# A change to a kernel

A Trainium2 kernel in raw Bass. Each change is traced through the code before it is run; then its result is given, and at the end why.

## The inputs

The reference program's inputs, by name, type and shape:

~~~text
x: float32 [2, 256, 512]
ctx_4096: float32 [2, 512, 512]
L0_attn_norm_w: float32 [512]
L0_attn_in_proj_w: float32 [18560, 512]
L0_attn_conv_w: float32 [10240, 4]
L0_attn_conv_b: float32 [10240]
L0_attn_dt_bias: float32 [128]
L0_attn_A_log: float32 [128]
L0_attn_Dp: float32 [128]
L0_attn_gnorm_w: float32 [8192]
L0_attn_out_proj_w: float32 [512, 8192]
L0_xattn_Wq: float32 [512, 512]
L0_xattn_Wk: float32 [512, 128]
L0_xattn_Wv: float32 [512, 128]
L0_xattn_Wo: float32 [512, 512]
L0_ffn_gate_w: float32 [513, 3]
L0_ffn_gate_b: float32 [3]
L0_ffn_w1: float32 [3, 512, 512]
L0_ffn_b1: float32 [3, 512]
L0_ffn_w2: float32 [3, 512, 512]
L0_ffn_b2: float32 [3, 512]
~~~

## The kernel

This version passes the check below. Parts that the changes do not touch are left out, as marked.

~~~python
from contextlib import ExitStack
import concourse.bass as bass
from concourse import mybir
ALU = mybir.AluOpType
ACT = mybir.ActivationFunctionType
AX = mybir.AxisListType
F32 = mybir.dt.float32
BF16 = mybir.dt.bfloat16
F32R = mybir.dt.float32r
P = 128
NB, SEQ, D = 2, 256, 512
T = NB * SEQ
TT = T // P
KD = D // P
HEADS, HD, GROUPS, NST = 128, 64, 8, 128
DIN = HEADS * HD
TILES = DIN // P
U = TILES // GROUPS
HG = HEADS // GROUPS
# ... lines 20 to 22 left out
EB = SEQ
CS = 512
# ... lines 25 to 29 left out
NE = 3
VIS = int(SEQ * 0.3)
SEL_B = 35
RING = 3
# ... lines 34 to 41 stand in the diff
    def tile(self, k):
        u = self.s - k
        if u >= 0:
            return (self.g, u) if self.new and u < U else None
        u += SLOTS
        return (self.before, u) if self.before is not None and u < U else None
WR = 3
def decoder_program(nc, A):
    with ExitStack() as ctx:
        x_acc = ctx.enter_context(nc.sbuf_tensor("x_acc", [P, TT, D], F32))
        early = EarlyInputs(nc, ctx)
# ... lines 53 to 58 left out
        at = 0
# ... lines 60 to 65 left out
def ssm_block(nc, A, x_acc, early):
    acs_rows = nc.dram_tensor("acs_rows", [HEADS, T], F32).ap()
    exp_acs = nc.dram_tensor("exp_acs", [HEADS, NB, P], F32).ap()
    with ExitStack() as ctx:
        def sb(name, shape, dt=F32):
            return ctx.enter_context(nc.sbuf_tensor(name, shape, dt))
        def sem(name):
            return ctx.enter_context(nc.semaphore(name))
        def bank(name):
            return ctx.enter_context(nc.psum_tensor(name, [P, 512], F32))
        proj_ps = [bank("proj_ps0"), bank("proj_ps1")]
        tr_ps = bank("tr_ps")
        y_ps = bank("y_ps")
        out_ps = [bank("out_ps%d" % t) for t in range(TT)]
        ident = sb("ident", [P, P])
        causal = sb("causal", [P, P])
        ones = sb("ones", [P, P])
        norm_w = sb("norm_w", [P, KD])
        conv_w = sb("conv_w", [P, TILES + 2 * GROUPS, KC])
        conv_b = sb("conv_b", [P, TILES + 2 * GROUPS])
        d_skip = sb("d_skip", [P, TILES])
        gnorm = sb("gnorm", [P, TILES])
        dt_bias = sb("dt_bias", [P, 1])
# ... lines 89 to 91 left out
        dt_tok = sb("dt_tok", [P, TT, HEADS])
        acs_tok = sb("acs_tok", [P, TT, HEADS])
        dtd_tok = sb("dtd_tok", [P, NB, HEADS])
# ... lines 95 to 103 left out
        cb = sb("cb", [P, T])
        cb_off = sb("cb_off", [P, NB, P])
        m_mat = sb("m_mat", [P, HG, T])
        conv_acc = sb("conv_acc", [P, 2, T])
        hid = sb("hid", [P, 2, T])
        gate = sb("gate", [P, 2, T])
# ... lines 110 to 117 left out
        rstd_g = sb("rstd_g", [P, TT])
        minus_half = sb("minus_half", [P, 8])
        ss = sb("ss", [P, TT])
        rs = sb("rs", [P, TT])
        lead = sb("lead", [P, 8])
        lead_act = sb("lead_act", [P, 2])
        bn6 = sb("bn6", [P, TT, 6])
        mv = sb("mv", [P, TT, 2])
        a_neg = sb("a_neg", [P, 1])
        a_exp = sb("a_exp", [P, 1])
        x_norm = m_mat[:, 0:4, :]
        dt_u = m_mat[:, 4, :]
        dt_abs = m_mat[:, 5, :]
        dt_e = m_mat[:, 6, :]
        dt_den = m_mat[:, 7, :]
        dt_z = m_mat[:, 8, :]
        dt_z2 = m_mat[:, 9, :]
        dt_s = m_mat[:, 10, :]
        dtT = m_mat[:, 11, :]
        acs = m_mat[:, 12, :]
        decT = m_mat[:, 14, 0:NB * P]
        eT = m_mat[:, 14, NB * P:2 * NB * P]
        aT = m_mat[:, 15, :]
        sq_junk = y_tmp[:, 0, :]
# ... lines 142 to 148 stand in the diff
        e_loaded = [sem(f"e_loaded{i}") for i in range(2)]; off_mat_done = sem("off_mat_done"); wo_loaded = [sem(f"wo_loaded{i}") for i in range(2)]
        scratch_out = sem("scratch_out");
        act_step = sem("act_step"); vec_step = sem("vec_step"); pool_step = sem("pool_step")
        pe_step = sem("pe_step")
        proj_ready = sem("proj_ready"); exp_done = sem("exp_done")
        tap_done = sem("tap_done"); conv_step = sem("conv_step"); conv_done = sem("conv_done")
        hid_ready = sem("hid_ready"); gate_done = sem("gate_done")
        tr_ready = sem("tr_ready"); hc_done = sem("hc_done"); hcd_done = sem("hcd_done")
        cb_ready = sem("cb_ready"); cb_done = sem("cb_done"); m_done = sem("m_done")
        y_ready = sem("y_ready"); within_done = sem("within_done")
        y_hi_done = sem("y_hi_done"); y_lo_done = sem("y_lo_done"); gated = sem("gated"); sq_done = sem("sq_done")
        squared = sem("squared"); wo_hi_done = sem("wo_hi_done"); wo_lo_done = sem("wo_lo_done"); ss_ready = sem("ss_ready"); ms_done = sem("ms_done")
# ... lines 161 to 173 stand in the diff
            sp.dma_start(w_dt, A["w_dt"]).then_inc(s_wdt, 16)
            def load_w(g, j):
                sp.dma_start(w_raw[:, j % WR], A["w_main"][bass.ds(g * PAIRS + j, 1)].rearrange(
                    "a p j k o -> (a p) j k o")).then_inc(w_loaded[j % WR], 16)
            def load_rows(g, u):
                sp.dma_start(m_mat[:, 2 * u:2 * u + 2, :],
                             acs_rows[bass.ds(g * HG + 2 * u, 2)].unsqueeze(0).to_broadcast([P, 2, T])
                             ).then_inc(row_loaded[u], 16)
            def load_e(g, u):
                src = exp_acs[bass.ds(g * HG + 2 * u, 2)]
                sp.dma_start(off_mat[:, u % 2], src.unsqueeze(0).to_broadcast([P, 2, NB, P])
                             ).then_inc(e_loaded[u % 2], 16)
# ... lines 186 to 188 left out
            for j in range(WR):
                load_w(0, j)
            for dst, src in ((conv_w, "conv_w"), (conv_b, "conv_b"), (d_skip, "d_skip"),
                             (gnorm, "gnorm")):
                sp.dma_start(dst[:], A[src]).then_inc(s_chan, 16)
# ... lines 194 to 210 stand in the diff
                load_w(g, j)
            def refill_wo(g, q):
                sp.wait_ge(wo_lo_done, U * g + 2 * (q - 2) + 2)
                load_wo(g, q)
# ... lines 215 to 220 left out
            def slot(at, last=False):
                s, g = at.s, at.g
                if at.tile(3):
                    refill_tile(*at.tile(3), last)
                if s + 4 < PAIRS:
                    refill_w(g, s + 4)
                elif not last:
                    refill_w(g + 1, s + 4 - PAIRS)
                if s in (4, 6):
                    refill_wo(g, s // 2)
                elif s == 8 and not last:
# ... lines 232 to 238 stand in the diff
                for s in range(3, SLOTS):
                    slot(Slot(s, g))
                for s in range(3):
                    slot(Slot(s, g + 1, g))
            for name, dst in (("wk", early.wk), ("ctxT", early.ctxT), ("wv", early.wv), ("wq", early.wq)):
                sp.dma_start(dst, A[name]).then_inc(early.loaded, 16)
            for s in range(3, SLOTS):
                slot(Slot(s, GROUPS - 1), True)
            sp.wait_ge(vec_step, V["ln"])
        @block.gpsimd
        def _(pool):
            nc.gpsimd.memset(minus_half[:], -0.5).then_inc(pool_step, 1)
            pool.wait_ge(pool_step, 1)
            pool.wait_ge(vec_step, V["ms"])
# ... lines 253 to 279 left out
            def slot(at):
                if at.tile(3):
                    gated_y(*at.tile(3))
                if at.tile(2):
                    off_matrix(*at.tile(2))
                if at.tile(3):
                    low_y(*at.tile(3))
                    add_sq(*at.tile(3))
                if at.s == 2 and at.before is not None:
                    pool.wait_ge(ms_done, at.before + 1 + 1)
                    nc.gpsimd.tensor_tensor(rstd_g[:], mean_sq[:], minus_half[:, 0:TT], ALU.pow
                                            ).then_inc(rstd_ready, 1)
# ... lines 292 to 298 left out
            for s in range(CUT, SLOTS):
                slot(Slot(s, GROUPS - 1))
            for s in range(CUT):
                slot(Slot(s, GROUPS, GROUPS - 1, False))
            pool.wait_ge(vec_step, V["var"])
# ... lines 304 to 331 stand in the diff
            def split_hi(g, n):
                j = n // 2
                act.wait_ge(w_loaded[j % WR], 16 * (PAIRS // WR * g + j // WR + 1))
# ... lines 335 to 344 stand in the diff
            def tap_c(g):
# ... lines 346 to 361 stand in the diff
                if u >= 2:
                    act.wait_ge(out_step, (U - 1) * g + u - 1)
                nc.scalar.activation(wo_hi[:, u % 2, :], wo_raw[:, u // 2 % 2, u % 2, :], ACT.Copy,
                                     scale=gnorm[:, bass.ds(g * U + u, 1)]).then_inc(wo_hi_done, 1)
            def high_y(g, u):
# ... lines 367 to 369 left out
                nc.scalar.copy(y_hi[:, u % 2, :], y_tmp[:, u % 2, :]).then_inc(y_hi_done, 1)
            def square(g, u):
                act.wait_ge(gated, U * g + u + 1)
                act.wait_ge(sq_done, U * g + u + 1)
                nc.scalar.activation(sq[:], y_tmp[:, u % 2, :], ACT.Square).then_inc(squared, 1)
            def magnitudes(g, u):
# ... lines 376 to 393 stand in the diff
                    tap_b(g)
                elif one:
                    tap_hid(*one)
                if at.new and not (last and 2 * s + 3 >= HV):
                    split_hi(g, 2 * s + 3)
                if at.new and s == 1:
                    silu_bc(g, 1)
                if three:
# ... lines 402 to 419 stand in the diff
                if three:
                    square(*three)
# ... lines 422 to 444 stand in the diff
                for s in range(CUT):
                    slot(Slot(s, g + 1, g))
            for s in range(CUT, SLOTS):
# ... lines 448 to 451 left out
        def _(dve):
            n = [0]
            def step(ins, name=None, wait=True):
                n[0] += 1
                ins.then_inc(vec_step, 1)
                if name:
                    assert V[name] == n[0], (name, n[0])
# ... lines 459 to 506 stand in the diff
                                        ).then_inc(h_low, 1)
            def split_lo(g, n):
                dve.wait_ge(w_hi_done, HV * g + n + 1)
                nc.vector.tensor_tensor(w_lo[:, n % WR].rearrange("p k o -> p (k o)"),
# ... lines 511 to 519 stand in the diff
                        acc[:, :, k:], src[:, :, :SEQ - k], conv_w[:, col, KC - 1 - k], acc[:, :, k:],
# ... lines 521 to 535 stand in the diff
                    hc[:, u % 2].rearrange("p c (h d) -> p c h d", h=2),
                    tr_ps[:].rearrange("p (c h d) -> p c h d", c=TT, h=2),
                    dt_tok[:, :, bass.ds(g * HG + 2 * u, 2)].unsqueeze(3).to_broadcast([P, TT, 2, HD]),
                    ALU.mult).then_inc(hc_done, 1)
                nc.vector.tensor_tensor(
                    hcd[:, u % 2].rearrange("p b (h d) -> p b h d", h=2),
                    tr_ps[:].rearrange("p (c h d) -> p c h d", c=TT, h=2)[:, 0:TT:2],
                    dtd_tok[:, :, bass.ds(g * HG + 2 * u, 2)].unsqueeze(3).to_broadcast([P, NB, 2, HD]),
                    ALU.mult).then_inc(hcd_done, 1)
            def mix_head(g, h):
                dve.wait_ge(exp_done, U * g + h // 2 + 1)
                nc.vector.tensor_tensor(m_mat[:, h, :], m_mat[:, h, :], cb[:], ALU.mult).then_inc(m_done, 1)
            def within(g, u):
                dve.wait_ge(y_ready, U * g + u + 1)
                if u >= 2:
                    dve.wait_ge(y_lo_done, U * g + u - 1 + 1)
                    dve.wait_ge(squared, U * g + u - 1)
                nc.vector.scalar_tensor_tensor(y_tmp[:, u % 2, :], hid[:, u % 2, :],
                                               d_skip[:, bass.ds(g * U + u, 1)], y_ps[:], ALU.mult, ALU.add
                                               ).then_inc(within_done, 1)
            def low_wo(g, u):
                dve.wait_ge(wo_hi_done, U * g + u + 1)
                nc.vector.scalar_tensor_tensor(wo_lo[:, u % 2, :], wo_raw[:, u // 2 % 2, u % 2, :],
                                               gnorm[:, bass.ds(g * U + u, 1)], wo_hi[:, u % 2, :].bitcast(F32),
# ... lines 560 to 569 stand in the diff
                                        y_ps[:].rearrange("p (c t) -> p c t", c=TT),
                                        causal[:].unsqueeze(1).to_broadcast([P, TT, P]), ALU.mult
                                        ).then_inc(cb_done, 1)
            def off_terms(g):
                dve.wait_ge(cb_ready, 2 * g + 2)
                nc.vector.tensor_copy(cb_off[:], tr_ps[:, NB * P:2 * NB * P].rearrange("p (b t) -> p b t", b=NB)
                                      ).then_inc(cb_done, 1)
            def mean(g, new):
# ... lines 578 to 581 left out
                nc.vector.tensor_scalar(mean_sq[:], tr_ps[:, 0:TT], 1.0 / GCH, EPS, ALU.mult, ALU.add
                                        ).then_inc(ms_done, 1)
# ... lines 584 to 590 left out
            def slot(at, last=False):
# ... lines 592 to 621 left out
                if at.new and s in ODD_AT:
                    if s < CUT:
                        odd_dif(g, ODD_AT[s])
                    elif not last:
# ... lines 626 to 638 stand in the diff
                for s in range(CUT):
                    slot(Slot(s, g + 1, g))
            for s in range(CUT, SLOTS):
# ... lines 642 to 644 left out
            dve.wait_ge(out_added, TT * (GROUPS + 1))
            for t in range(TT):
                step(nc.vector.bn_stats(bn6[:, t, :], x_acc[:, t, :]), wait=t == TT - 1)
            for t in range(TT):
                step(nc.vector.bn_aggr(mv[:, t, :], bn6[:, t, :]), wait=t == TT - 1)
            step(nc.vector.tensor_scalar(ss[:], mv[:, :, 1], EPS, None, ALU.add), "var")
            dve.wait_ge(pool_step, 3)
            for t in range(TT):
                step(nc.vector.tensor_scalar(x_acc[:, t, :], x_acc[:, t, :], mv[:, t, 0:1], rs[:, t:t + 1],
                                             ALU.subtract, ALU.mult), "ln" if t == TT - 1 else None, wait=False)
        @block.tensor
        def _(pe):
# ... lines 657 to 709 stand in the diff
                    pe.wait_ge(within_done, U * before + U)
                for c in range(TT):
# ... lines 712 to 719 stand in the diff
                                           start=True, stop=True)
                ins.then_inc(cb_ready, 1)
            def transposes(g, u, before):
                if u:
# ... lines 724 to 730 stand in the diff
                pe.wait_ge(hid_ready, (U + 2) * g + 3 + u + 1)
                for c in range(TT):
                    cols = slice(c * P, (c + 1) * P)
                    ins = nc.tensor.transpose(tr_ps[:, cols], hid[:, u % 2, cols], ident[:])
                ins.then_inc(tr_ready, 1)
            def within(g, u):
                if u == 0:
                    pe.wait_ge(cb_done, 2 * g + 1)
# ... lines 739 to 741 left out
                pe.wait_ge(m_done, HG * g + 2 * u + 2)
                pe.wait_ge(off_mat_done, U * g + u + 1)
                pe.wait_ge(hcd_done, U * g + u + 1)
                for c in range(TT):
                    cols = slice(c * P, (c + 1) * P)
# ... lines 747 to 777 left out
            def slot(at):
                s, g = at.s, at.g
                if at.new:
                    project(g, 2 * s)
                if s == 2 and at.before is not None:
                    sums(at.before, at.new)
                if at.new and s == 2:
                    off_products(g)
                if at.new:
                    project(g, 2 * s + 1)
                if s == 3 and at.before is not None:
                    out_proj(at.before, U - 1)
                elif s != 2 and at.tile(4):
# ... lines 791 to 802 stand in the diff
                for s in range(CUT):
                    slot(Slot(s, g + 1, g))
            for s in range(CUT, SLOTS):
# ... lines 806 to 808 left out
def attention_ffn_block(nc, A, x_acc, early):
# ... lines 810 to 813 left out
    with ExitStack() as ctx:
        def sb(name, shape, dt=F32):
            return ctx.enter_context(nc.sbuf_tensor(name, shape, dt))
        def sem(name):
            return ctx.enter_context(nc.semaphore(name))
# ... lines 819 to 824 left out
        ident = sb("ident2", [P, P])
# ... lines 826 to 837 left out
        first = sb("first", [P, P])
# ... lines 839 to 859 left out
        var = sb("varb", [P, TT])
        rs = sb("rsb", [P, TT])
        minus_half = sb("minus_halfb", [P, 8])
        lead = sb("leadb", [P, 8])
# ... lines 864 to 874 left out
        coef = sb("coef", [P, TT, NE])
# ... lines 876 to 980 left out
        def _(act):
# ... lines 982 to 998 left out
            def exps(kv, n):
                act.wait_ge(sc_ready, 8 * kv + n + 1)
                nc.scalar.activation(probs[:, n % 2, :], sc_ps[n % 2][:].rearrange("p a k -> p (a k)"), ACT.Exp
                                     ).then_inc(probs_done, 1)
# ... lines 1003 to 1033 left out
        def _(dve):
# ... lines 1035 to 1043 left out
            for b in range(NB):
                cols = slice(b * CS, (b + 1) * CS)
# ... lines 1046 to 1191 left out
        def _(pe):
# ... lines 1193 to 1363 left out
            ins.then_inc(sel_ready, 1)
            pe.wait_ge(w2_in, 16)
            pe.wait_ge(chain, SEL_B)
            down(0)
# ... lines 1368 to 1375 stand in the diff
    import numpy as np
    import concourse.bacc as bacc
    from concourse.bass_utils import run_bass_kernel_spmd
# ... lines 1379 to 1393 left out
    parts["w_dt"] = weight_tiles(wi[2 * DIN + 2 * GROUPS * NST:])[0]
# ... lines 1395 to 1435 left out
~~~

## The check

Each version is built for the chip and then run in the instruction-level simulator with its race detector on. The run must end, and the outputs must be finite and agree with the reference within bounds. A version can fail by a data race, a semaphore race, a deadlock, NaN or inf, wrong values, a read of memory that it has not written, or a refusal by the build. The simulator fills memory that was never written with NaN and refuses most reads of bytes that still belong to an earlier tile.

## Change 1, to the kernel above

~~~diff
--- before.py
+++ after.py
@@ -34,8 +34,9 @@
 PAIRS = U + 1
 SLOTS = PAIRS
 CUT = 4
+LOG1P = (2.000000007681759, 0.6666632164138134, 0.400245952306249, 0.2796515774527401, 0.28157778365472114)
 ODD_AT = {4: 0, 5: 1, 6: 2, 7: 3, 8: 4, 0: 5, 1: 6, 2: 7}
-ABS_AT = {5: 0, 6: 1, 7: 2, 8: 3, 0: 4, 1: 5, 2: 6, 3: 7}
+ABS_AT = {5: (0,), 6: (1,), 7: (2,), 8: (3,), 1: (4, 5), 2: (6,), 3: (7,)}
 class Slot:
     def __init__(self, s, g, before=None, new=True):
         self.s, self.g, self.before, self.new = s, g, before, new
@@ -142,7 +143,7 @@
         w_dt = gate[:, 0, :].rearrange("p (k o) -> p k o", k=KD)
         hT = [conv_acc[:, 0, :], conv_acc[:, 1, :], hid[:, 0, :], hid[:, 1, :]]
         x_tok = wo_raw[:].rearrange("p a b d -> p (a b) d")
-        h_split = sem("h_split"); h_low = sem("h_low"); s_const = sem("s_const"); s_chan = sem("s_chan"); s_x = sem("s_x"); s_wdt = sem("s_wdt")
+        h_split = sem("h_split"); h_low = sem("h_low"); s_const = sem("s_const"); s_chan = sem("s_chan"); s_x = [sem(f"s_x{t}") for t in range(TT)]; s_wdt = sem("s_wdt")
         w_loaded = [sem(f"w_loaded{i}") for i in range(WR)]
         w_hi_done = sem("w_hi_done"); w_lo_done = sem("w_lo_done")
         row_loaded = [sem(f"row_loaded{u}") for u in range(U)]; dif_odd = sem("dif_odd"); abs_done = sem("abs_done")
@@ -161,13 +162,15 @@
         rstd_ready = sem("rstd_ready"); out_step = sem("out_step"); out_ready = sem("out_ready"); out_added = sem("out_added")
         block = ctx.enter_context(nc.Block())
         HV = 2 * PAIRS
+        first_ps = (proj_ps[0], proj_ps[1], out_ps[1], out_ps[2])
         def hid_half(u):
             return 2 + 2 * u
         def gate_half(u):
             return 3 + 2 * u
         @block.sync
         def _(sp):
-            sp.dma_start(x_tok[:], A["x"]).then_inc(s_x, 16)
+            for t in range(TT):
+                sp.dma_start(x_tok[:, t], A["x"][:, t]).then_inc(s_x[t], 16)
             for dst, src in ((ident, "ident"), (causal, "causal"), (norm_w, "norm_w"), (dt_bias, "dt_bias"),
                              (a_log, "a_log")):
                 sp.dma_start(dst[:], A[src]).then_inc(s_const, 16)
@@ -194,17 +197,23 @@
             sp.wait_ge(vec_step, V["x2"])
             load_wo(0, 0)
             load_wo(0, 1)
+            sp.wait_ge(w_lo_done, 2)
+            load_w(0, WR)
             sp.wait_ge(vec_step, V["acs"])
             sp.dma_start(acs_rows, acs).then_inc(scratch_out, 16)
+            sp.wait_ge(scratch_out, 16)
+            load_rows(0, 0)
             sp.wait_ge(act_step, S["eT"])
             sp.dma_start(exp_acs.rearrange("h b t -> h (b t)"), eT).then_inc(scratch_out, 16)
+            load_rows(0, 1)
             sp.wait_ge(scratch_out, 32)
+            load_e(0, 0)
+            load_rows(0, 2)
+            load_e(0, 1)
+            for u in range(3, 5):
+                load_rows(0, u)
             sp.wait_ge(vec_step, V["start"])
-            for u in range(4):
-                load_rows(0, u)
-            load_e(0, 0)
-            load_e(0, 1)
-            for u in range(4, U):
+            for u in range(5, U):
                 load_rows(0, u)
             def refill_w(g, j):
                 sp.wait_ge(w_lo_done, HV * g + 2 * (j - WR) + 2)
@@ -232,7 +241,6 @@
                     refill_wo(g + 1, 0)
                 elif s == 1 and at.before is not None:
                     refill_wo(g, 1)
-            refill_w(0, 3)
             for s in range(3):
                 slot(Slot(s, 0))
             with sp.Fori(0, GROUPS - 1) as g:
@@ -304,28 +312,16 @@
             nc.gpsimd.tensor_tensor(rs[:], ss[:], minus_half[:, 0:TT], ALU.pow).then_inc(pool_step, 1)
         @block.scalar
         def _(act):
-            act.wait_ge(s_x, 16)
+            act.wait_ge(vec_step, 1)
+            for k, s in enumerate((hid_ready, gate_done)):
+                nc.scalar.copy(lead_act[:, k:k + 1], ones[:, 0:1]).then_inc(s, 1)
             for t in range(TT):
+                act.wait_ge(s_x[t], 16)
                 nc.scalar.activation(sq_junk, x_tok[:, t, :], ACT.Square, accum_out=ss[:, t:t + 1]).then_inc(act_step, 1)
                 if t < TT - 1:
                     act.wait_ge(act_step, t + 1)
             act.wait_ge(s_const, 5 * 16)
             nc.scalar.activation(a_exp[:], a_log[:], ACT.Exp).then_inc(act_step, 1)
-            act.wait_ge(pe_step, E["dt"])
-            act.wait_ge(vec_step, V["u"])
-            nc.scalar.activation(dt_abs, dt_u, ACT.Abs).then_inc(act_step, 1)
-            act.wait_ge(act_step, 6)
-            nc.scalar.activation(dt_e, dt_abs, ACT.Exp, scale=-1.0).then_inc(act_step, 1)
-            act.wait_ge(vec_step, V["acs"])
-            for b in range(NB):
-                last = acs[:, b * EB + P - 1:b * EB + P]
-                nc.scalar.activation(decT[:, b * P:(b + 1) * P], acs[:, b * EB:b * EB + P], ACT.Exp, bias=last,
-                                     scale=-1.0).then_inc(act_step, 1)
-            nc.scalar.activation(eT.rearrange("p (b t) -> p b t", b=NB),
-                                 acs.rearrange("p (b t) -> p b t", b=NB)[:, :, P:2 * P], ACT.Exp).then_inc(act_step, 1)
-            act.wait_ge(s_chan, 4 * 16)
-            for k, s in enumerate((hid_ready, gate_done)):
-                nc.scalar.copy(lead_act[:, k:k + 1], ones[:, 0:1]).then_inc(s, 1)
             for k in range(KD):
                 act.wait_ge(vec_step, V["hT%d" % k])
                 nc.scalar.copy(h_hi[:, k, :], hT[k]).then_inc(h_split, 1)
@@ -335,10 +331,12 @@
                 act.wait_ge(proj_ready, HV * g + n + 1)
                 nc.scalar.copy(w_hi[:, n % WR].rearrange("p k o -> p (k o)"),
                                w_raw[:, j % WR, n % 2].rearrange("p k o -> p (k o)")).then_inc(w_hi_done, 1)
-            def tap(g, n, col, ps):
+            def tap(g, n, col, ps, acc=None):
                 act.wait_ge(proj_ready, HV * g + (hid_half(n - 2) if n >= 2 else n) + 1 + WR)
-                act.wait_ge(hid_ready, (U + 2) * g + max(n - 1, 0) + 1)
-                nc.scalar.activation(conv_acc[:, n % 2, :], ps[:], ACT.Identity, bias=conv_b[:, col],
+                if acc is None:
+                    act.wait_ge(hid_ready, (U + 2) * g + max(n - 1, 0) + 1)
+                    acc = conv_acc[:, n % 2, :]
+                nc.scalar.activation(acc, ps[:], ACT.Identity, bias=conv_b[:, col],
                                      scale=conv_w[:, col, KC - 1]).then_inc(tap_done, 1)
             def tap_b(g):
                 tap(g, 0, bass.ds(TILES + g, 1), proj_ps[0])
@@ -346,16 +344,18 @@
                 tap(g, 1, bass.ds(TILES + GROUPS + g, 1), proj_ps[1])
             def tap_hid(g, u):
                 tap(g, 2 + u, bass.ds(g * U + u, 1), proj_ps[0])
-            def silu(g, n, dst):
+            def silu(g, n, dst, acc=None):
                 act.wait_ge(conv_done, (U + 2) * g + n + 1 + 1)
-                nc.scalar.activation(dst, conv_acc[:, n % 2, :], ACT.Silu).then_inc(hid_ready, 1)
+                nc.scalar.activation(dst, conv_acc[:, n % 2, :] if acc is None else acc, ACT.Silu
+                                     ).then_inc(hid_ready, 1)
             def silu_bc(g, n):
                 silu(g, n, bT[:] if n == 0 else cT[:])
             def silu_hid(g, u):
                 silu(g, 2 + u, hid[:, u % 2, :])
-            def silu_gate(g, u):
+            def silu_gate(g, u, ps=None):
                 act.wait_ge(proj_ready, HV * g + gate_half(u) + 1 + WR)
-                nc.scalar.activation(gate[:, u % 2, :], proj_ps[1][:], ACT.Silu).then_inc(gate_done, 1)
+                nc.scalar.activation(gate[:, u % 2, :], (proj_ps[1] if ps is None else ps)[:], ACT.Silu
+                                     ).then_inc(gate_done, 1)
             def scale_wo(g, u):
                 if u % 2 == 0:
                     act.wait_ge(wo_loaded[u // 2 % 2], 16 * (2 * g + u // 4 + 1))
@@ -376,18 +376,54 @@
                 act.wait_ge(row_loaded[u], 16 * g + 16)
                 for c in range(TT):
                     cols = slice(c * P, (c + 1) * P)
-                    nc.scalar.activation(m_mat[:, 2 * u, cols], m_mat[:, 2 * u, cols], ACT.Abs, scale=-1.0,
-                                         bias=acs_tok[:, c, bass.ds(g * HG + 2 * u, 1)])
-                act.wait_ge(dif_odd, U * g + u + 1)
-                nc.scalar.activation(m_mat[:, 2 * u + 1, :], m_mat[:, 2 * u + 1, :], ACT.Abs).then_inc(abs_done, 1)
+                    ins = nc.scalar.activation(m_mat[:, 2 * u, cols], m_mat[:, 2 * u, cols], ACT.Abs, scale=-1.0,
+                                               bias=acs_tok[:, c, bass.ds(g * HG + 2 * u, 1)])
+                ins.then_inc(abs_done, 1)
             def exps(g, u):
                 act.wait_ge(abs_done, U * g + u + 1)
+                act.wait_ge(dif_odd, U * g + u + 1)
                 nc.scalar.activation(m_mat[:, 2 * u:2 * u + 2, :], m_mat[:, 2 * u:2 * u + 2, :], ACT.Exp, scale=-1.0
                                      ).then_inc(exp_done, 1)
-            act.wait_ge(vec_step, V["start"])
             for n in range(WR):
                 split_hi(0, n)
-            def slot(at, early_rows=False, last=False):
+            act.wait_ge(pe_step, E["dt"])
+            nc.scalar.activation(dt_abs, y_ps[:], ACT.Abs, bias=dt_bias[:]).then_inc(act_step, 1)
+            act.wait_ge(act_step, 6)
+            nc.scalar.activation(dt_e, dt_abs, ACT.Exp, scale=-1.0).then_inc(act_step, 1)
+            act.wait_ge(s_chan, 4 * 16)
+            act.wait_ge(h_low, KD)
+            tap_b(0)
+            split_hi(0, 3)
+            tap_c(0)
+            split_hi(0, 4)
+            tap(0, 2, slice(0, 1), first_ps[2], hid[:, 1, :])
+            split_hi(0, 5)
+            act.wait_ge(vec_step, V["acs"])
+            for b in range(NB):
+                last = acs[:, b * EB + P - 1:b * EB + P]
+                nc.scalar.activation(decT[:, b * P:(b + 1) * P], acs[:, b * EB:b * EB + P], ACT.Exp, bias=last,
+                                     scale=-1.0).then_inc(act_step, 1)
+            nc.scalar.activation(eT.rearrange("p (b t) -> p b t", b=NB),
+                                 acs.rearrange("p (b t) -> p b t", b=NB)[:, :, P:2 * P], ACT.Exp).then_inc(act_step, 1)
+            silu_bc(0, 0)
+            silu_gate(0, 0, first_ps[3])
+            split_hi(0, 6)
+            act.wait_ge(vec_step, V["start"])
+            magnitudes(0, 0)
+            silu_bc(0, 1)
+            tap_hid(0, 1)
+            magnitudes(0, 1)
+            silu(0, 2, hid[:, 0, :], hid[:, 1, :])
+            split_hi(0, 7)
+            split_hi(0, 8)
+            exps(0, 0)
+            exps(0, 1)
+            magnitudes(0, 2)
+            silu_gate(0, 1)
+            silu_hid(0, 1)
+            magnitudes(0, 3)
+            magnitudes(0, 4)
+            def slot(at, early=False, last=False):
                 s, g = at.s, at.g
                 one, three = at.tile(1), at.tile(3)
                 if at.new and s == 0:
@@ -402,18 +438,16 @@
                     high_y(*three)
                     scale_wo(*three)
                 if at.new and s == 0:
-                    if not early_rows:
-                        exps(g, 0)
-                        exps(g, 1)
+                    exps(g, 0)
+                    exps(g, 1)
                     tap_c(g)
                 elif one:
                     silu_gate(*one)
                 if at.new and not (last and 2 * s + 4 >= HV):
                     split_hi(g, 2 * s + 4)
                 if at.new and s == 0:
-                    if not early_rows:
-                        exps(g, 2)
-                        exps(g, 3)
+                    exps(g, 2)
+                    exps(g, 3)
                     silu_bc(g, 0)
                 elif one:
                     silu_hid(*one)
@@ -422,23 +456,17 @@
                 if at.new and s == 4:
                     for u in range(4, U):
                         exps(g, u)
-                if at.new and s in ABS_AT and not early_rows:
-                    if s < CUT:
-                        magnitudes(g, ABS_AT[s])
-                    elif not last:
-                        magnitudes(g + 1, ABS_AT[s])
-            slot(Slot(0, 0), True)
-            for u in range(2):
+                if at.new and not early:
+                    for u in ABS_AT.get(s, ()):
+                        if s < CUT:
+                            magnitudes(g, u)
+                        elif not last:
+                            magnitudes(g + 1, u)
+            slot(Slot(3, 0), True)
+            exps(0, 2)
+            exps(0, 3)
+            for u in range(5, U):
                 magnitudes(0, u)
-            for u in range(2):
-                exps(0, u)
-            for u in range(2, 5):
-                magnitudes(0, u)
-            slot(Slot(1, 0))
-            for u in range(2, 4):
-                exps(0, u)
-            slot(Slot(2, 0))
-            slot(Slot(3, 0))
             with act.Fori(0, GROUPS - 1) as g:
                 for s in range(CUT, SLOTS):
                     slot(Slot(s, g))
@@ -459,48 +487,22 @@
                 if wait:
                     dve.wait_ge(vec_step, n[0])
             step(nc.vector.memset(ones[:], 1.0))
+            nc.vector.memset(rstd_g[:], 0.0).then_inc(out_added, TT)
+            for k, s in enumerate((conv_done, ms_done, y_lo_done)):
+                nc.vector.memset(lead[:, k:k + 1], 0.0).then_inc(s, 1)
+            nc.vector.memset(lead[:, 6:7], 0.0).then_inc(proj_ready, WR)
+            nc.vector.memset(lead[:, 7:8], 0.0).then_inc(sq_done, 1)
             dve.wait_ge(act_step, 4)
             step(nc.vector.tensor_scalar(ss[:], ss[:], 1.0 / D, EPS, ALU.mult, ALU.add), "ms")
             dve.wait_ge(pool_step, 2)
             for t in range(TT):
                 step(nc.vector.tensor_scalar(x_norm[:, t, :], x_tok[:, t, :], rs[:, t:t + 1], None, ALU.mult),
                      "xn" if t == TT - 1 else None, wait=t == TT - 1)
-            step(nc.vector.tensor_scalar(x_acc[:], x_tok[:], 2.0, None, ALU.mult), "x2")
             dve.wait_ge(s_const, 5 * 16)
             for k in range(KD):
                 dve.wait_ge(pe_step, k + 1)
-                step(nc.vector.tensor_scalar(hT[k], proj_ps[k % 2][:], norm_w[:, k:k + 1], None, ALU.mult),
+                step(nc.vector.tensor_scalar(hT[k], out_ps[k][:], norm_w[:, k:k + 1], None, ALU.mult),
                      "hT%d" % k)
-            dve.wait_ge(pe_step, E["dt"])
-            step(nc.vector.tensor_scalar(dt_u, proj_ps[0][:], dt_bias[:], None, ALU.add), "u")
-            dve.wait_ge(act_step, 7)
-            step(nc.vector.tensor_scalar(dt_den, dt_e, 2.0, None, ALU.add))
-            step(nc.vector.reciprocal(dt_den, dt_den))
-            step(nc.vector.tensor_tensor(dt_z, dt_e, dt_den, ALU.mult))
-            step(nc.vector.tensor_tensor(dt_z2, dt_z, dt_z, ALU.mult))
-            step(nc.vector.tensor_scalar(dt_s, dt_z2, 2.0 / 17, None, ALU.mult))
-            for k in range(15, 1, -2):
-                step(nc.vector.scalar_tensor_tensor(dt_s, dt_s, 2.0 / k, dt_z2, ALU.add, ALU.mult))
-            step(nc.vector.scalar_tensor_tensor(dt_s, dt_s, 2.0, dt_z, ALU.add, ALU.mult))
-            step(nc.vector.scalar_tensor_tensor(dtT, dt_u, 0.0, dt_s, ALU.max, ALU.add), "dtT")
-            dve.wait_ge(act_step, 5)
-            step(nc.vector.tensor_scalar(a_neg[:], a_exp[:], -1.0, None, ALU.mult))
-            step(nc.vector.tensor_scalar(aT, dtT, a_neg[:], None, ALU.mult))
-            for c in range(TT):
-                step(nc.vector.tensor_tensor_scan(acs[:, c * P:(c + 1) * P], ones[:], aT[:, c * P:(c + 1) * P],
-                                                  0.0, ALU.mult, ALU.add), "acs" if c == TT - 1 else None)
-            dve.wait_ge(pe_step, E["dt_tr"])
-            step(nc.vector.tensor_copy(dt_tok[:], tr_ps[:].rearrange("p (c h) -> p c h", c=TT)))
-            dve.wait_ge(pe_step, E["acs_tr"])
-            step(nc.vector.tensor_copy(acs_tok[:], out_ps[0][:].rearrange("p (c h) -> p c h", c=TT)))
-            dve.wait_ge(pe_step, E["dec_tr"])
-            step(nc.vector.tensor_tensor(dtd_tok[:], y_ps[:, 0:NB * P].rearrange("p (b h) -> p b h", b=NB),
-                                         dt_tok[:, 0:TT:2, :], ALU.mult), "start")
-            nc.vector.memset(rstd_g[:], 0.0).then_inc(out_added, TT)
-            for k, s in enumerate((conv_done, ms_done, y_lo_done)):
-                nc.vector.memset(lead[:, k:k + 1], 0.0).then_inc(s, 1)
-            nc.vector.memset(lead[:, 6:7], 0.0).then_inc(proj_ready, WR)
-            nc.vector.memset(lead[:, 7:8], 0.0).then_inc(sq_done, 1)
             for k in range(KD):
                 dve.wait_ge(h_split, k + 1)
                 nc.vector.tensor_tensor(h_lo[:, k, :], hT[k], h_hi[:, k, :].bitcast(F32), ALU.subtract
@@ -511,9 +513,9 @@
                                         w_raw[:, n // 2 % WR, n % 2].rearrange("p k o -> p (k o)"),
                                         w_hi[:, n % WR].rearrange("p k o -> p (k o)").bitcast(F32), ALU.subtract
                                         ).then_inc(w_lo_done, 1)
-            def conv(g, n, col, ps, between=None):
+            def conv(g, n, col, ps, acc=None):
                 dve.wait_ge(tap_done, (U + 2) * g + n + 1)
-                acc = conv_acc[:, n % 2, :].rearrange("p (b t) -> p b t", b=NB)
+                acc = (conv_acc[:, n % 2, :] if acc is None else acc).rearrange("p (b t) -> p b t", b=NB)
                 src = ps[:].rearrange("p (b t) -> p b t", b=NB)
                 for k in range(1, KC):
                     ins = nc.vector.scalar_tensor_tensor(
@@ -521,15 +523,13 @@
                         ALU.mult, ALU.add)
                     if k < KC - 1:
                         ins.then_inc(conv_step, 1)
-                        if between and k == 1:
-                            between()
                         dve.wait_ge(conv_step, (KC - 2) * ((U + 2) * g + n) + k)
                     else:
                         ins.then_inc(conv_done, 1)
-            def conv_bc(g, n, between=None):
-                conv(g, n, bass.ds(TILES + GROUPS * n + g, 1), proj_ps[n], between)
-            def conv_hid(g, u, between=None):
-                conv(g, 2 + u, bass.ds(g * U + u, 1), proj_ps[0], between)
+            def conv_bc(g, n):
+                conv(g, n, bass.ds(TILES + GROUPS * n + g, 1), proj_ps[n])
+            def conv_hid(g, u):
+                conv(g, 2 + u, bass.ds(g * U + u, 1), proj_ps[0])
             def to_tokens(g, u):
                 dve.wait_ge(tr_ready, U * g + u + 1)
                 nc.vector.tensor_tensor(
@@ -560,10 +560,11 @@
                                                ALU.mult, ALU.subtract).then_inc(wo_lo_done, 1)
             def odd_dif(g, u):
                 dve.wait_ge(row_loaded[u], 16 * g + 16)
-                row = m_mat[:, 2 * u + 1, :].rearrange("p (c t) -> p c t", c=TT)
-                nc.vector.tensor_tensor(row, row,
-                                        acs_tok[:, :, bass.ds(g * HG + 2 * u + 1, 1)].to_broadcast([P, TT, P]),
-                                        ALU.subtract).then_inc(dif_odd, 1)
+                for c in range(TT):
+                    row = m_mat[:, 2 * u + 1, c * P:(c + 1) * P]
+                    ins = nc.vector.tensor_scalar(row, row, acs_tok[:, c, bass.ds(g * HG + 2 * u + 1, 1)], 0.0,
+                                                  ALU.subtract, ALU.max)
+                ins.then_inc(dif_odd, 1)
             def pair_terms(g):
                 dve.wait_ge(cb_ready, 2 * g + 1)
                 nc.vector.tensor_tensor(cb[:].rearrange("p (c t) -> p c t", c=TT),
@@ -626,13 +627,57 @@
                         odd_dif(g + 1, ODD_AT[s])
             for first in range(WR):
                 split_lo(0, first)
+            step(nc.vector.tensor_scalar(x_acc[:], x_tok[:], 2.0, None, ALU.mult), "x2")
+            dve.wait_ge(act_step, 6)
+            step(nc.vector.tensor_scalar(dt_u, y_ps[:], dt_bias[:], None, ALU.add), "u")
+            dve.wait_ge(act_step, 7)
+            step(nc.vector.tensor_scalar(dt_den, dt_e, 2.0, None, ALU.add))
+            step(nc.vector.reciprocal(dt_den, dt_den))
+            step(nc.vector.tensor_tensor(dt_z, dt_e, dt_den, ALU.mult))
+            step(nc.vector.tensor_tensor(dt_z2, dt_z, dt_z, ALU.mult))
+            step(nc.vector.tensor_scalar(dt_s, dt_z2, LOG1P[-1], None, ALU.mult))
+            for coef in LOG1P[-2:0:-1]:
+                step(nc.vector.scalar_tensor_tensor(dt_s, dt_s, coef, dt_z2, ALU.add, ALU.mult))
+            step(nc.vector.scalar_tensor_tensor(dt_s, dt_s, LOG1P[0], dt_z, ALU.add, ALU.mult))
+            step(nc.vector.scalar_tensor_tensor(dtT, dt_u, 0.0, dt_s, ALU.max, ALU.add), "dtT")
+            dve.wait_ge(act_step, 5)
+            step(nc.vector.tensor_scalar(a_neg[:], a_exp[:], -1.0, None, ALU.mult))
+            step(nc.vector.tensor_scalar(aT, dtT, a_neg[:], None, ALU.mult))
+            for c in range(TT):
+                step(nc.vector.tensor_tensor_scan(acs[:, c * P:(c + 1) * P], ones[:], aT[:, c * P:(c + 1) * P],
+                                                  0.0, ALU.mult, ALU.add), "acs" if c == TT - 1 else None)
+            split_lo(0, 3)
+            dve.wait_ge(pe_step, E["dt_tr"])
+            step(nc.vector.tensor_copy(dt_tok[:], tr_ps[:].rearrange("p (c h) -> p c h", c=TT)))
+            dve.wait_ge(pe_step, E["acs_tr"])
+            step(nc.vector.tensor_copy(acs_tok[:], out_ps[0][:].rearrange("p (c h) -> p c h", c=TT)))
+            dve.wait_ge(pe_step, E["dec_tr"])
+            step(nc.vector.tensor_tensor(dtd_tok[:], y_ps[:, 0:NB * P].rearrange("p (b h) -> p b h", b=NB),
+                                         dt_tok[:, 0:TT:2, :], ALU.mult), "start")
             dve.wait_ge(s_chan, 4 * 16)
-            for u in range(5):
+            conv_bc(0, 0)
+            split_lo(0, 4)
+            conv_bc(0, 1)
+            odd_dif(0, 0)
+            split_lo(0, 5)
+            conv(0, 2, slice(0, 1), first_ps[2], acc=hid[:, 1, :])
+            split_lo(0, 6)
+            odd_dif(0, 1)
+            pair_terms(0)
+            off_terms(0)
+            mix_head(0, 0)
+            mix_head(0, 1)
+            to_tokens(0, 0)
+            conv_hid(0, 1)
+            split_lo(0, 7)
+            split_lo(0, 8)
+            odd_dif(0, 2)
+            odd_dif(0, 3)
+            to_tokens(0, 1)
+            odd_dif(0, 4)
+            slot(Slot(3, 0))
+            for u in range(5, U):
                 odd_dif(0, u)
-            slot(Slot(0, 0))
-            slot(Slot(1, 0))
-            slot(Slot(2, 0))
-            slot(Slot(3, 0))
             with dve.Fori(0, GROUPS - 1) as g:
                 for s in range(CUT, SLOTS):
                     slot(Slot(s, g))
@@ -657,53 +702,35 @@
             pe.wait_ge(vec_step, V["xn"])
             pe.wait_ge(s_const, 5 * 16)
             for k in range(KD):
-                if k >= 2:
-                    pe.wait_ge(vec_step, V["hT%d" % (k - 2)])
                 for t in range(TT):
-                    ins = nc.tensor.transpose(proj_ps[k % 2][:, t * P:(t + 1) * P],
-                                              x_norm[:, t, k * P:(k + 1) * P], ident[:])
+                    ins = nc.tensor.transpose(out_ps[k][:, t * P:(t + 1) * P], x_norm[:, t, k * P:(k + 1) * P],
+                                              ident[:])
                 ins.then_inc(pe_step, 1)
-            pe.wait_ge(vec_step, V["hT%d" % (KD - 1)])
             pe.wait_ge(s_wdt, 16)
             for k in range(KD):
-                ins = nc.tensor.matmul(proj_ps[0][:], w_dt[:, k, :], hT[k], start=k == 0, stop=k == KD - 1)
+                pe.wait_ge(vec_step, V["hT%d" % k])
+                ins = nc.tensor.matmul(y_ps[:], w_dt[:, k, :], hT[k], start=k == 0, stop=k == KD - 1)
             ins.then_inc(pe_step, 1)
-            pe.wait_ge(vec_step, V["dtT"])
-            for c in range(TT):
-                ins = nc.tensor.transpose(tr_ps[:, c * P:(c + 1) * P], dtT[:, c * P:(c + 1) * P], ident[:])
-            ins.then_inc(pe_step, 1)
-            pe.wait_ge(vec_step, V["acs"])
-            for c in range(TT):
-                ins = nc.tensor.transpose(out_ps[0][:, c * P:(c + 1) * P], acs[:, c * P:(c + 1) * P], ident[:])
-            ins.then_inc(pe_step, 1)
-            pe.wait_ge(act_step, 9)
-            for b in range(NB):
-                ins = nc.tensor.transpose(y_ps[:, b * P:(b + 1) * P], decT[:, b * P:(b + 1) * P], ident[:])
-            ins.then_inc(pe_step, 1)
-            pe.wait_ge(vec_step, V["start"])
-            pe.wait_ge(h_low, KD)
-            pe.wait_ge(s_chan, 4 * 16)
-            def project(g, n, ks=range(KD)):
-                ps = proj_ps[n % 2]
-                if 0 in ks:
-                    pe.wait_ge(w_lo_done, HV * g + n + 1)
-                    if n == 0:
-                        pe.wait_ge(conv_done, (U + 2) * g + 1)
-                    elif n == 1:
-                        pe.wait_ge(gate_done, U * g + 1)
-                    elif n == 3:
-                        pe.wait_ge(conv_done, (U + 2) * g + 2 + 1)
-                    elif n % 2:
-                        pe.wait_ge(gate_done, U * g + (n - 3) // 2 + 1)
-                    else:
-                        u = (n - 2) // 2
-                        pe.wait_ge(conv_done, (U + 2) * g + (u + 2 if u else 1) + 1)
-                for k in ks:
+            def products(ps, n):
+                for k in range(KD):
                     for i, (w, h) in enumerate(((w_hi, h_hi), (w_hi, h_lo), (w_lo, h_hi))):
                         ins = nc.tensor.matmul(ps[:], w[:, n % WR, k, :], h[:, k, :], start=k == 0 and i == 0,
                                                stop=k == KD - 1 and i == 2)
-                if KD - 1 in ks:
-                    ins.then_inc(proj_ready, 1)
+                ins.then_inc(proj_ready, 1)
+            def project(g, n):
+                pe.wait_ge(w_lo_done, HV * g + n + 1)
+                if n == 0:
+                    pe.wait_ge(conv_done, (U + 2) * g + 1)
+                elif n == 1:
+                    pe.wait_ge(gate_done, U * g + 1)
+                elif n == 3:
+                    pe.wait_ge(conv_done, (U + 2) * g + 2 + 1)
+                elif n % 2:
+                    pe.wait_ge(gate_done, U * g + (n - 3) // 2 + 1)
+                else:
+                    u = (n - 2) // 2
+                    pe.wait_ge(conv_done, (U + 2) * g + (u + 2 if u else 1) + 1)
+                products(proj_ps[n % 2], n)
             def pair_products(g, before):
                 pe.wait_ge(hid_ready, (U + 2) * g + 2 + 1)
                 if before is not None:
@@ -712,8 +739,9 @@
                     cols = slice(c * P, (c + 1) * P)
                     ins = nc.tensor.matmul(y_ps[:, cols], bT[:, cols], cT[:, cols], start=True, stop=True)
                 ins.then_inc(cb_ready, 1)
-            def off_products(g):
-                pe.wait_ge(hcd_done, U * g + 1)
+            def off_products(g, first=False):
+                if not first:
+                    pe.wait_ge(hcd_done, U * g + 1)
                 for b in range(NB):
                     early_s, late_t = slice(b * EB, b * EB + P), slice(b * EB + P, (b + 1) * EB)
                     ins = nc.tensor.matmul(tr_ps[:, (NB + b) * P:(NB + b + 1) * P], bT[:, early_s], cT[:, late_t],
@@ -724,7 +752,7 @@
                     pe.wait_ge(hcd_done, U * g + u)
                 elif before is not None:
                     pe.wait_ge(hcd_done, U * before + U)
-                if u == 1:
+                if u == 1 or before is None:
                     pe.wait_ge(cb_done, 2 * g + 2)
                     if before is not None:
                         pe.wait_ge(ms_done, before + 1 + 1)
@@ -791,12 +819,41 @@
                     out_proj(*at.tile(4))
                 if at.tile(2):
                     within(*at.tile(2))
+                if at.new and s == 1:
+                    pair_products(g, at.before)
                 if at.tile(1):
                     transposes(*at.tile(1), at.before)
-                if at.new and s == 1:
-                    pair_products(g, at.before)
-            for s in range(CUT):
-                slot(Slot(s, 0))
+            pe.wait_ge(h_low, KD)
+            for n in range(WR):
+                pe.wait_ge(w_lo_done, n + 1)
+                products(first_ps[n], n)
+            pe.wait_ge(vec_step, V["dtT"])
+            for c in range(TT):
+                ins = nc.tensor.transpose(tr_ps[:, c * P:(c + 1) * P], dtT[:, c * P:(c + 1) * P], ident[:])
+            ins.then_inc(pe_step, 1)
+            pe.wait_ge(vec_step, V["acs"])
+            for c in range(TT):
+                ins = nc.tensor.transpose(out_ps[0][:, c * P:(c + 1) * P], acs[:, c * P:(c + 1) * P], ident[:])
+            ins.then_inc(pe_step, 1)
+            pe.wait_ge(act_step, S["eT"] - 1)
+            for b in range(NB):
+                ins = nc.tensor.transpose(y_ps[:, b * P:(b + 1) * P], decT[:, b * P:(b + 1) * P], ident[:])
+            ins.then_inc(pe_step, 1)
+            pe.wait_ge(w_lo_done, 4)
+            products(first_ps[3], 3)
+            pe.wait_ge(w_lo_done, 5)
+            pe.wait_ge(conv_done, 1 + 1)
+            products(proj_ps[0], 4)
+            pe.wait_ge(vec_step, V["start"])
+            pair_products(0, None)
+            off_products(0, True)
+            pe.wait_ge(w_lo_done, 6)
+            pe.wait_ge(conv_done, 2 + 1)
+            products(proj_ps[1], 5)
+            transposes(0, 0, None)
+            within(0, 0)
+            transposes(0, 1, None)
+            slot(Slot(3, 0))
             with pe.Fori(0, GROUPS - 1) as g:
                 for s in range(CUT, SLOTS):
                     slot(Slot(s, g))
@@ -1368,8 +1425,8 @@
             up(2)
             down(1)
             down(2)
-V = {"ms": 2, "xn": 6, "x2": 7, "hT0": 8, "hT1": 9, "hT2": 10, "hT3": 11, "u": 12, "dtT": 26, "acs": 32,
-     "start": 35, "var": 44, "ln": 48}
+V = {"ms": 2, "xn": 6, "hT0": 7, "hT1": 8, "hT2": 9, "hT3": 10, "x2": 11, "u": 12, "dtT": 22, "acs": 28,
+     "start": 31, "var": 40, "ln": 44}
 S = {"eT": 10}
 E = {"dt": 5, "dt_tr": 6, "acs_tr": 7, "dec_tr": 8}
 def kernel(**inputs):
~~~

### Trace

1. Hunks in order.
- `LOG1P` is new. `ABS_AT` drops slot 0 and gives slot 1 two tiles.
- `s_x` becomes four semaphores, one per token tile of `x_tok`.
- `first_ps` maps halves 0 to 3 to proj_ps0, proj_ps1, out_ps[1], out_ps[2].
- The SP queue loads weight pair 3, rows 0 to 4 and both `off_mat` slots earlier.
- ACT emits its leads first, takes Abs straight from `y_ps`, and has a hand-written order for group 0.
- `tap`, `silu` and `silu_gate` take an optional accumulator or bank.
- `magnitudes` loses the Abs of the odd row, and `exps` waits on `dif_odd`.
- DVE: leads move to the front, the dt chain follows the splits with a new polynomial, `conv` takes `acc`, and `odd_dif` becomes four `tensor_scalar`.
- PE: hT transposes go to out_ps[k], dt products to `y_ps`, and the prologue is hand-written. `pair_products` now precedes `transposes`.
- The `V` numbers change.

2. Step counts. Memset is 1, ms 2, xn 3 to 6, hT 7 to 10, x2 11, u 12, then den, reciprocal, z, z2 at 13 to 16 and the first `dt_s` at 17. `LOG1P[-2:0:-1]` has indices 3, 2, 1, giving 18 to 20, then 21, and dtT 22. Next come a_neg 23, aT 24, scans 25 to 28 (acs 28), 29, 30, start 31. From start to var is 9, as before (35 to 44), so var is 40 and ln 44. The asserts hold. On ACT: squares 4, a_exp 5, Abs 6, Exp 7, decT 8 and 9, eT 10; `S["eT"] - 1` is 9.

3. Does the new polynomial give log1p? With z = e/(2+e), the chain makes z·(c0 + z2·(c1 + z2·(c2 + z2·(c3 + z2·c4)))). The coefficients lie close to 2, 2/3, 2/5, 2/7 and a raised tail, for z up to 1/3. The values agree.

4. Banks. `out_ps[k]` is written by the hT transposes and read at hT k; PE waits each `hT%d` before the dt products, so out_ps[1] and out_ps[2] are free for products 2 and 3 and out_ps[0] for acs_tr. On `y_ps`, ACT reads it first and `dve.wait_ge(act_step, 6)` puts the DVE read after it. No two engines meet in the bank. The dec_tr transposes wait for act_step 9, which follows acs (28), which follows the u read (12).

5. Aliases. conv_acc[:, 0:2] and hid hold hT. The first tap waits for `E["dt"]` and `h_low` of KD, so PE, ACT and DVE reads of hT are over, hid[:, 1] included. gate[:, 0] holds w_dt, whose last read is also E["dt"]. Rows 0 to 3 overlay x_norm, read before hT. Rows 4 to 9 overlay dt_u through dt_z2, last read no later than dtT. Rows 10 to 15 hold dt_s, dtT, acs, decT, eT and aT; their loads keep the start wait, and eT's own DMA is covered by `scratch_out` 32.

6. DRAM scratch: only one DMA is in flight on `scratch_out` at a time. The first wait for 16 precedes the second DMA, and load_e follows the wait for 32, so a partial count cannot mislead.

7. Is there a cycle in the prologue? Leads give proj_ready 3, so splits 0 to 2 run. Product 0 gives 4; tap_b (4) and split 3 (4) follow. Product 1 gives 5 for tap_c and split 4; product 2 gives 6 for the hid tap and split 5. dt_tr, acs_tr, dec_tr and start then run. split_lo 3 lets product 3 run (7); conv 0 gives conv_done 2 and split_lo 4, so product 4 runs (8). After both silu_bc, hid_ready is 3 and the pair products run. Product 5 (9) needs w_lo 6 and conv_done 3, both issued by DVE before `mix_head(0, 0)`.

Split 8 on ACT needs 9 and w_loaded[1] of 32. That load is in SP slot 0, behind w_lo_done 4, which is met. exps(0, 0) then runs, m_done reaches 2 and DVE reaches to_tokens. transposes(0, 0) needs hid_ready 4, from silu(0, 2, ...) on ACT, and cb_done 2, whose two increments precede on DVE. silu_hid(0, 1) needs conv_done 5 from conv_hid(0, 1), after to_tokens(0, 0), which needs only transposes(0, 0). No cycle appears. The DVE slot body is left out, so its mix order at slot 3 stays unread.

8. Accumulator reuse: `silu(0, 2, hid[:, 0, :], hid[:, 1, :])` reads hid[:, 1] after conv_done 4, and silu_hid(0, 1) overwrites it only after conv_done 5 from conv_hid(0, 1), which follows to_tokens(0, 0) and so transposes(0, 0) with its wait for hid_ready 4, this silu's own increment.

9. Steady loop: ABS_AT covers 5, 6, 7, 8 for tiles 0 to 3 of the next group and 1, 2, 3 for 4 to 7, each once. Group 0 has 0 to 4 by hand and 5 to 7 after slot 3. Moving pair_products ahead of transposes at s = 1 leaves its y_ps wait and its hid_ready wait of 3 intact; tile(1) there needs a later hid_ready anyway.

10. The decay value in odd rows. Formerly DVE stored row minus acs_tok and ACT applied Abs. Now DVE runs `ALU.subtract, ALU.max` with scalar 0.0, and no Abs follows; `exps` applies Exp with scale -1. What sign has the difference? `a_neg` is -a_exp, so negative; dtT is a softplus, so positive; aT is negative and the scan over each 128 tokens makes acs decrease. `bT` is the stationary operand and `cT` the moving one, so cb has source s on partitions and target t on columns. The row holds acs at t, acs_tok the value at s.

For the kept causal entries t >= s, acs_t - acs_s is at most 0. For example, with acs_s = -1 and acs_t = -4 the difference is -3, max gives 0 and Exp gives 1; the former result was exp(-3), about 0.05.

11. Could the mask or layout save this? The positive differences that max retains sit at t < s, which `causal` discards. decT is exp(last - acs), which agrees with a decreasing acs. Even heads still use Abs of acs_s - row and stay right. So each odd head of each group loses its within-chunk decay on every causal pair off the diagonal: finite numbers, no decay.

12. Operand legality in that hunk: the scalar is an fp32 [P, 1] slice of acs_tok, data are fp32 in SBUF, and the four column blocks are disjoint. The last of four increments `dif_odd` on an in-order engine. No refusal or race is seen there.

13. Weighing: ordering, banks and counts close on the printed lines, while step 10's fault is certain on every schedule. Half the heads' mixing matrices carry 1 where a decay belongs, and this enters y, the gated norm and the output. Values stay finite, since Exp sees only non-positive arguments. The forecast is wrong values; an unseen ordering fault in the left-out slots is the lesser possibility.

Verdict before the run: it gives wrong values (chance of passing: 4 in 100).

### Result

The version failed with a data race.

~~~text
RaceCondition: Single-core race (core 0)
READ(cb) without proper synchronization with prior op WRITE(cb) which is DVE instruction #66, but this READ is only synchronized with DVE instructions through #60.
Prior Instruction I-1773 : DVE TensorTensor wait:S[cb_ready]>=1 out=[dt.float32@cb_set:[[512, 128], [1, 512]]] in=[dt.float32@y_ps_set:[[512, 128], [1, 512]], dt.float32@causal_set:[[128, 128], [0, 4], [1, 128]]] op=AluOpType.mult  update:S[cb_done]++1
Current Instruction I-1777 : DVE TensorTensor wait:S[exp_done]>=1 out=[dt.float32@m_mat_set:[[8192, 128], [1, 512]]] in=[dt.float32@m_mat_set:[[8192, 128], [1, 512]], dt.float32@cb_set:[[512, 128], [1, 512]]] op=AluOpType.mult  update:S[m_done]++1
~~~

## Trying a fix

The prior DVE #66 is the `cb` write of `pair_terms(0)`; the current read is `mix_head(0, 0)`, ordered only behind DVE work through #60. The new prologue places that read directly after `off_terms(0)`. Its `exp_done` wait proves that ACT consumed the odd row of `odd_dif(0, 0)`, an earlier DVE instruction, and nothing about #66. Queue order does not cover the result's landing. A repair must make DVE wait for the mask product: `cb_done` at 2 counts both increments, and stands once before both heads. Step 10 names a second fault, hidden by the race: `ALU.max` erases odd decay. `ALU.min` keeps the non-positive exponent, and `exps` must then take the odd row unnegated, still without an Abs.

~~~diff
--- before.py
+++ after.py
@@ -383,5 +383,6 @@
                 act.wait_ge(abs_done, U * g + u + 1)
                 act.wait_ge(dif_odd, U * g + u + 1)
-                nc.scalar.activation(m_mat[:, 2 * u:2 * u + 2, :], m_mat[:, 2 * u:2 * u + 2, :], ACT.Exp, scale=-1.0
+                nc.scalar.activation(m_mat[:, 2 * u, :], m_mat[:, 2 * u, :], ACT.Exp, scale=-1.0)
+                nc.scalar.activation(m_mat[:, 2 * u + 1, :], m_mat[:, 2 * u + 1, :], ACT.Exp
                                      ).then_inc(exp_done, 1)
             for n in range(WR):
@@ -564,5 +565,5 @@
                     row = m_mat[:, 2 * u + 1, c * P:(c + 1) * P]
                     ins = nc.vector.tensor_scalar(row, row, acs_tok[:, c, bass.ds(g * HG + 2 * u + 1, 1)], 0.0,
-                                                  ALU.subtract, ALU.max)
+                                                  ALU.subtract, ALU.min)
                 ins.then_inc(dif_odd, 1)
             def pair_terms(g):
@@ -666,4 +667,5 @@
             pair_terms(0)
             off_terms(0)
+            dve.wait_ge(cb_done, 2)
             mix_head(0, 0)
             mix_head(0, 1)
~~~

Both `cb_done` increments are issued before the new wait and depend on no mix, so it adds no cycle and orders #66 before the reads. Odd rows become exp(min(difference, 0)): the causal decay, and a finite 1 where the mask is 0. The second Exp carries `exp_done` for both on an in-order engine, so its count holds. The left-out DVE slot body may still hide another ordering fault; a pass is more likely than not. Chance of passing: 77 in 100.

The patched version passed the check.

The pass confirms that the wait on `cb_done` and the odd-row hunks together satisfy the check; neither was tested alone, and the patched version was not run on a chip. For the check the wait cures the race, with slightly more order than needed: count 1 belongs to the `cb` write, while 2 also awaits `cb_off`. "Queue order does not cover the result's landing" holds for the check; as a statement about a chip it is too broad here, since `off_terms` intervenes. One Exp becomes two.

## Why change 1 failed

The rule of the check: a DVE instruction that reads what an earlier DVE instruction wrote needs a wait that covers that write, or an explicit drain between them; program order on DVE does not count. `exp_done` here reaches back to the last instruction of `conv(0, 2, ...)`, through the `conv_done` wait in `silu`. Before the change `mix_head` ran inside the slot code, where left-out lines likely supplied the order.

The second rule is one of sign: where `acs` falls, `ALU.max` with 0.0 erases the decay in the row minus `acs_tok`. `ALU.min` with an unnegated Exp keeps it, as the former Abs with the negated Exp did.

The Trainium skill's VectorE page agrees that DRAIN does not make a same-engine read after write safe, but its measurements also say that one intervening DVE op removes the stale read, and `off_terms` intervenes. This concerns the unordered read alone, not the value fault of step 10.

On a chip. Only the checker objects to this; by the code and the pages no harm to the result on a chip follows (not run).

The trace in hindsight. Step 7 finds no cycle, which holds, but it missed the fault. It followed `exps(0, 0)` to "m_done reaches 2" only to look for a cycle and did not ask whether `exp_done` covers the `cb` write. Step 13's "ordering, banks and counts close on the printed lines" is therefore false for that write and its read, and its weighing put an ordering fault only in the left-out slots, though this one stands in the printed prologue and stops the run before any output is compared.

Step 10 holds by the code, but no run shows its fault alone: the race stopped the failing version, and the patched version mends both together.

To carry over. When a change reorders DVE work, take each DVE instruction that reads an earlier DVE result, however far apart the two stand, and trace what the waits before it prove, back to the last DVE instruction they cover. A value fault found elsewhere does not end that check.
